# A change to a kernel

A Trainium2 kernel in raw Bass. Each change is traced through the code before it is run; then its result is given, and at the end why.

## The inputs

The reference program's inputs, by name, type and shape:

~~~text
L0_attn_x: float32 [2, 1024, 128]
L0_attn_Wq: float32 [128, 128]
L0_attn_bq: float32 [128]
L0_attn_Wk: float32 [128, 128]
L0_attn_bk: float32 [128]
L0_attn_Wv: float32 [128, 128]
L0_attn_bv: float32 [128]
L0_attn_Wo: float32 [128, 128]
L0_attn_bo: float32 [128]
L0_ffn_router_w: float32 [128, 8]
L0_ffn_router_b: float32 [8]
L0_ffn_expert_up: float32 [8, 512, 128]
L0_ffn_expert_down: float32 [8, 128, 512]
L1_attn_norm_w: float32 [128]
L1_attn_x_proj_w: float32 [136, 128]
L1_attn_dt_proj_w: float32 [128, 8]
L1_attn_dt_proj_b: float32 [128]
L1_attn_A_log: float32 [128, 64]
L1_attn_D: float32 [128]
L1_attn_out_proj_w: float32 [128, 128]
L1_ffn_w_router: float32 [128, 8]
L1_ffn_b_router: float32 [8]
L1_ffn_w1: float32 [8, 128, 256]
L1_ffn_b1: float32 [8, 256]
L1_ffn_w2: float32 [8, 256, 128]
L1_ffn_b2: float32 [8, 128]
~~~

## The kernel

This version passes the check below. Parts that the changes do not touch are left out, as marked.

~~~python
from contextlib import ExitStack
import numpy as np
import concourse.bass as bass
from concourse import mybir
ACT = mybir.ActivationFunctionType
ALU = mybir.AluOpType
AX = mybir.AxisListType
F32 = mybir.dt.float32
F32R = mybir.dt.float32r
BF16 = mybir.dt.bfloat16
I32 = mybir.dt.int32
U32 = mybir.dt.uint32
P = 128
D = 128
B, S = 2, 1024
T = B * S
NT = T // P
TB = 512
NTB = T // TB
TPB = TB // P
E = 8
F0 = 512
F1 = 256
LN_EPS = 1e-5
H, HD = 16, 8
HG = 4
HR = 64
HP = P // HR
# ... lines 29 to 33 left out
ST_ = S // P
SCALE = HD ** -0.5
# ... lines 36 to 49 left out
KR = 12
RUNS = ((0, 3), (3, 2), (5, 1))
DG = 10
# ... lines 53 to 55 left out
NPART = 3
# ... lines 57 to 61 left out
SIDE0 = GW0 + 8192
HT = NT // B
NTL = HT + E - 1
TOP = 2
NTG = TOP * HT + E - 1
LOADS = ((0, 2), (2, 7), (7, NTL))
STORES = ((0, 5), (5, 10), (10, 13), (13, NTL))
# ... lines 69 to 83 stand in the diff
        def sb(name, shape, dt=F32):
            return ctx.enter_context(nc.sbuf_tensor(name, shape, dt))
        def sem(name):
            return ctx.enter_context(nc.semaphore(name))
        x = sb("x", [P, NT, D])
        xf = x[:].rearrange("p i d -> p (i d)")
        xn = sb("xn", [P, NT, D])
        xnT = sb("xnT", [P, T])
        ident = sb("ident", [P, P])
        stats = sb("stats", [P, TPB, 6])
        mv = sb("mv", [P, TPB, 2])
        veps = sb("veps", [P, NT])
        eps = sb("eps", [P, 1])
# ... lines 97 to 100 left out
        rw = [sb("rw0", [P, E]), sb("rw1", [P, E])]
        rb = [sb("rb0", [P, E]), sb("rb1", [P, E])]
        b1c = sb("b1c", [P, E, F1 // P])
# ... lines 104 to 139 left out
        gshift = sb("gshift", [P, B, HT, E + 1])
        gexpert_of = sb("gexpert_of", [P, B, NTG], I32)
        gslot_of = sb("gslot_of", [P, B, TOP, HT], U32)
        gweight = sb("gweight", [P, B, TOP, HT])
# ... lines 144 to 148 left out
        token_of = sb("token_of", [P, NT], I32)
# ... lines 150 to 155 left out
        def at(a0, n):
            assert a0 + n <= ARENA
            return arena[:, a0:a0 + n]
        wup = at(GW0, E * F0).rearrange("p (e f) -> p e f", e=E)
        wdn = at(GW0 + E * F0, E * F0).rearrange("p (e c d) -> p e c d", e=E, d=D)
        stage_f = at(SIDE0, 4096)
        table = at(SIDE0 + 4096, ST_ * D)
# ... lines 163 to 176 stand in the diff
        hT = at(35840, 2 * F1).rearrange("p (a c n) -> p a c n", a=2, c=F1 // P)
        hrow = at(SIDE0 + 3328, 2 * F1).rearrange("p (a f) -> p a f", a=2)
# ... lines 179 to 235 left out
        ps = ctx.enter_context(nc.psum_tensor("ps", [P, 8, 512], F32))
        first_in = sem("first_in")
        x1_in = sem("x1_in")
        x_in = sem("x_in")
        route_in = sem("route_in")
# ... lines 241 to 247 stand in the diff
        alog_exp = sem("alog_exp")
        aw_in = sem("aw_in")
        stored = sem("stored")
        written = sem("written")
# ... lines 252 to 260 left out
        rstd_ready = sem("rstd_ready")
        pool_step = sem("pool_step")
        pool_steps = [0]
        LN = {k: sem(f"ln_{k}") for k in (
# ... lines 265 to 273 stand in the diff
        RT = {k: sem(f"rt_{k}") for k in (
# ... lines 275 to 284 stand in the diff
            ready = NTB // B if n > 0 and PLAN[n - 1][1] in (0, 1) else 0
            stages.append({"name": name, "kind": kind, "ready": ready, **count})
# ... lines 287 to 290 left out
        gelus = [st for st in stages if st["kind"] == 0]
        relus = [st for st in stages if st["kind"] == 1]
# ... lines 293 to 295 left out
        def opening_tasks(st):
            blocks = range(st["ready"], NTB)
# ... lines 298 to 343 stand in the diff
            "returned_copied", "s_done", "max_done", "max_part", "negmax_ready",
            "st_done", "exp_done", "cut", "pv_done", "o_copied", "o_turned", "o_summed", "o_normed", "ctxT_turned", "ctxT_ready",
            "proj_done", "proj_added")}
        SC = {k: sem(f"scan_{k}") for k in (
# ... lines 348 to 394 left out
        after = [gelus[1]]
        early_tasks = rows_of(after[0], 0) + [(after[0], w, 0) for w in GROUTED]
        def task_bank(st, what, g):
            return (0 if what == "turn" else 1) if (st, what, g) in early_tasks else (6 if what == "turn" else 7)
        def route_bank(st, b):
# ... lines 400 to 406 stand in the diff
                    yield from extra.get(m, [])
# ... lines 408 to 414 stand in the diff
            yield from [("returned", 0, n) for n in range(NRE)]
        second_tasks = [(gelus[0], "gadd", 1)] + rows_of(stage_of["attention"], 1) + [(stage_of["attention"], "qkv", 1)]
# ... lines 417 to 430 left out
        def _(sp):
            x_dram = t_in["x"].rearrange("(i p) d -> p i d", p=P)
            sp.dma_start(x[:, 0:TPB, :], x_dram[:, 0:TPB, :]).then_inc(first_in, 16)
            for dst, name in ((ident[:], "ident"), (rw[0][:], "rw0")):
                sp.dma_start(dst, t_in[name]).then_inc(first_in, 16)
            sp.dma_start(x[:, TPB:HT, :], x_dram[:, TPB:HT, :]).then_inc(x1_in, 16)
# ... lines 437 to 471 stand in the diff
                sp.dma_start(dst[:], t_in[name]).then_inc(later_in, 16)
            for n, name in enumerate(("bq", "bk", "bv")):
                sp.dma_start(bqkv[:, n * D:(n + 1) * D], t_in[name].partition_broadcast(P)).then_inc(later_in, 16)
            sp.dma_start(bo[:], t_in["bo"].partition_broadcast(P)).then_inc(later_in, 16)
            for dst, name in ((xpw, "xpw"), (xpb, "xpb"), (dtw, "dtw"), (dtb, "dtb"), (dskip, "dskip"), (opw, "opw"),
# ... lines 477 to 489 stand in the diff
                if v >= 3:
# ... lines 491 to 494 left out
            gelu_fetch(1, 0)
# ... lines 496 to 505 stand in the diff
                    sp.wait_ge(rows_moved[b], MOVE * (2 * m + 1))
# ... lines 507 to 510 left out
                def put(b, stores):
                    for i0, i1 in stores:
                        sp.wait_ge(RT["y_copied"], (st["half"] + b) * NTL + i1)
                        sp.dma_start(scratch[f"ys{b}"][i0 * P:i1 * P, :].rearrange("(i p) d -> p i d", p=P), yt[:, b, i0:i1, :]
# ... lines 515 to 522 stand in the diff
            relu_tiles(relus[0])
            if "scan" in stage_of:
                sp.wait_ge(apart_step, 5)
                sp.dma_start(scratch["ap"].rearrange("a d n -> d a n"), apart[:]).then_inc(stored, 16)
# ... lines 527 to 534 left out
                def fetch_inputs(k):
                    for r in range(RG):
                        m2, hh = r // 2, r % 2
                        for c0, na in RUNS:
                            rows = slice(32 * r + 2 * c0, 32 * r + 2 * c0 + 2 * na)
# ... lines 540 to 596 left out
        def x_tile(st, i):
            return xw[:, i, D:2 * D] if st is relus[-1] else x[:, i, :]
# ... lines 599 to 604 stand in the diff
            if what == "qkv":
# ... lines 606 to 674 left out
        def gelu_mixture_tensor(e, st, nxt):
            nf = F0 // P
            before, along, _, _ = gelu_tasks(st, nxt)
# ... lines 678 to 680 left out
            def keep(n):
                for i in range(n):
                    e.matmul(ps[:, 5, P:4 * P], identb[:], ones_b[:].unsqueeze(1).to_broadcast([P, 3, P]), start=True, stop=True)
            for s in range(B * NTG + 2):
                n = st["ghalf"] * NTG + s
                if s < B * NTG:
                    b, i = divmod(s, NTG)
                    if s == 0:
                        at_least(e, GT["y_copied"], n)
# ... lines 690 to 696 stand in the diff
                        e.wait_ge(GT["slots_ready"], st["ghalf"] + b + 1)
                    g = [i0 <= i < i1 for i0, i1 in GLOADS].index(True)
# ... lines 699 to 705 stand in the diff
                    of[s - 1] = e.value_load(gexpert_of[0:1, b1, i1:i1 + 1], min_val=0, max_val=E - 1)
                    e.wait_ge(GT["xT_ready"], n1 + 1)
                    e.wait_ge(GT["weight_copied"], n1 + 1)
# ... lines 709 to 714 left out
                if s >= 2:
                    n2, ex = n - 2, of[s - 2]
# ... lines 717 to 721 left out
                    mm.then_inc(GT["y_done"], 1)
                for task in along.get(s, []):
# ... lines 724 to 730 stand in the diff
            for task in before:
# ... lines 732 to 735 left out
            e.wait_ge(pool_step, B2_STEPS)
            e.wait_ge(GT["y_copied"], len(gelus) * B * NTG)
# ... lines 738 to 746 stand in the diff
                        b, i = divmod(s, NTL)
                        if i == 0:
                            at_least(e, RT["xT_ready"], n)
# ... lines 750 to 757 stand in the diff
                            e.wait_ge(xt_in[b][g], 16 * (len(gelus) + m + 1))
                        at_least(e, RT["xT_ready"], n)
                        e.transpose(ps[:, 5, 0:P], (xt[:, b, i, :], xtw[:, b, i, 0:D])[m], ident[:]).then_inc(RT["t1_done"], 1)
                    if first + 1 <= s <= last:
                        n1 = n - 1
                        b1, i1 = divmod(s - 1, NTL)
# ... lines 764 to 768 left out
                    if first + 2 <= s <= last + 1:
                        n2 = n - 2
# ... lines 771 to 1061 left out
        def task_scalar(e, st, what, g):
            if what == "stats":
                e.wait_ge(LN["var_ready"], st["norm"] + g + 1)
                e.activation(std[:, 0:TPB], mv[:, 0:TPB, 1], ACT.Sqrt, bias=eps[:, 0:1]).then_inc(LN["std_ready"], 1)
            elif what == "turn":
# ... lines 1067 to 1072 stand in the diff
                e.activation(gshift[:, g], gshift[:, g], ACT.Exp).then_inc(GT["exp_done"], 1)
            elif what == "rweights":
                q = st["half"] + g
                e.wait_ge(RT["shifted"], q + 1)
                e.wait_ge(RT["picked"], q + 1)
                e.activation(shifted8[:, g], shifted8[:, g], ACT.Exp).then_inc(RT["exp_done"], 1)
        def gelu_mixture_scalar(e, st, nxt):
            before, _, along, _ = gelu_tasks(st, nxt)
# ... lines 1081 to 1087 stand in the diff
                if s < B * NTG:
                    e.wait_ge(GT["t1_done"], n + 1)
                    at_least(e, GT["up_done"], n - 1)
                    e.copy(gxT[:, n % 2, :], ps[:, 2 + n % 2, 0:P]).then_inc(GT["xT_ready"], 1)
# ... lines 1092 to 1100 left out
                if 1 <= s <= B * NTG:
                    n1 = n - 1
                    e.wait_ge(GT["up_done"], n1 + 1)
                    at_least(e, GT["y_done"], n1 - 1)
                    e.activation(ghT[:, n1 % 2, :], ps[:, n1 % 2, :], ACT.Gelu).then_inc(GT["act_done"], 1)
                if s >= 2:
# ... lines 1107 to 1124 stand in the diff
                        e.wait_ge(RT["t1_done"], n + 1)
                        at_least(e, RT["up_done"], n - 1)
                        e.copy(xsT[:, n % 2, :], ps[:, 5, 0:P]).then_inc(RT["xT_ready"], 1)
                    if first + 2 <= s <= last + 1:
                        n2 = n - 2
# ... lines 1130 to 1141 left out
        def unit_scalar(e, items, u, par, first):
            for what, k, n in items:
                v, vp = u + k, (par + k) % 2
                if what == "returned":
                    pair, half = n % 2, n // 2
# ... lines 1147 to 1149 left out
                elif what == "st":
                    m, pair = n // 2, n % 2
# ... lines 1152 to 1322 left out
        def split_heads(e, finish, u, par, at, which):
# ... lines 1324 to 1326 left out
            for a in range(3):
# ... lines 1328 to 1331 left out
                if a < 2:
                    for c in which:
                        n = (Q_PARTS, K_PARTS)[c][a][0]
                        ins = e.tensor_tensor(rests[c], full[c] if a == 0 else rests[c],
# ... lines 1336 to 1352 left out
        def _(e):
            def pool_chain(ins):
                pool_steps[0] += 1
                ins.then_inc(pool_step, 1)
                e.wait_ge(pool_step, pool_steps[0])
# ... lines 1358 to 1375 left out
            def pool_unit(u, par, at):
# ... lines 1377 to 1389 left out
                for m in range(NST - 4, NST):
                    cut(u, m)
# ... lines 1392 to 1398 stand in the diff
                e.wait_ge(AT["rotated"], 1)
                place_v(0, 0, 0)
# ... lines 1401 to 1420 left out
            def scan_pool(e):
# ... lines 1422 to 1432 left out
                for t in range(1, NSTEP):
                    u, t4 = t // TU, t % TU
                    for n in range(YP):
# ... lines 1436 to 1443 left out
                        e.tensor_tensor(hsf[t % 3][:, cols], decayf[u % 2][:, t4 * W + cols.start:t4 * W + cols.stop],
                                        hsf[(t - 1) % 3][:, cols], ALU.mult).then_inc(SC["pool_multiplied"], 1)
            def clear_pads():
                for words in padf:
                    ins = e.memset(words, 0.0)
# ... lines 1449 to 1460 stand in the diff
                    pool_chain(e.tensor_tensor(b2r, b2r, rows.to_broadcast([NPART, E * D]), ALU.mult))
                    pool_chain(e.tensor_tensor(bias, bias, b2r, ALU.subtract))
# ... lines 1463 to 1481 stand in the diff
                    gelu_scatter(0, 0)
# ... lines 1483 to 1514 stand in the diff
                else:
                    rows_out(st)
            def rows_out(st):
                for b in range(B):
                    for i in range(NTL):
                        row = xtw[:, b, i]
# ... lines 1521 to 1528 stand in the diff
            def link(ins):
                chained[0] += 1
                ins.then_inc(chain, 1)
                e.wait_ge(chain, chained[0])
            def task_vector(st, what, g):
                if what in ("rpick", "rslots", "rweights", "add"):
                    return route_vector(st, what, g)
                if what in ("gpick", "gslots", "gweights", "gadd"):
                    return top_vector(st, what, g)
                if what == "qkv":
                    if g == 0:
                        e.wait_ge(later_in, LATER)
                    qkv_bias(2 * g)
                    return qkv_bias(2 * g + 1)
                blk = bass.ds(g * TPB, TPB)
                if st is gelus[0] and (what, g) == ("stats", 1):
                    e.wait_ge(x1_in, 16)
                if st is gelus[0] and (what, g) == ("stats", 2):
                    e.wait_ge(x_in, 16)
                if what == "stats":
                    n = st["norm"] + g
                    if not (isinstance(n, int) and n == 0):
                        e.wait_ge(LN["xn_ready"], st["norm"] + g)
                        e.sem_inc(waited, 1)
                    for j in range(TPB):
                        ins = e.bn_stats(stats[:, j, :], x_tile(st, g * TPB + j))
                    ins.then_inc(LN["step"], 1)
                    e.wait_ge(LN["step"], n + 1)
                    e.sem_inc(waited, 1)
                    for j in range(TPB):
                        ins = e.bn_aggr(mv[:, j, :], stats[:, j, :])
                    ins.then_inc(LN["var_ready"], 1)
                elif what == "norm":
                    n = st["norm"] + g
                    e.wait_ge(LN["std_ready"], n + 1)
                    e.wait_ge(LN["var_ready"], n + 1)
                    turned = st["turn"] + g
                    if st["kind"] != "scan" and not (isinstance(turned, int) and turned == 0):
                        e.wait_ge(LN["tp_done"], turned)
                    if st["kind"] == 1 and st["half"] > 0 and g == 0:
                        e.wait_ge(SC["yT_ready"], NUN)
                    e.reciprocal(rstd[:, 0:TPB], std[:, 0:TPB]).then_inc(rstd_ready, 1)
                    e.wait_ge(rstd_ready, n + 1)
                    if st["kind"] == "scan":
                        e.tensor_copy(allvar[:, blk], mv[:, 0:TPB, 1])
                        e.tensor_copy(allrstd[:, blk], rstd[:, 0:TPB])
                    for j in range(TPB):
                        ins = e.tensor_scalar(n_tile(st, g * TPB + j), x_tile(st, g * TPB + j),
                                              mv[:, j, 0:1], rstd[:, j:j + 1], ALU.subtract, ALU.mult)
                    ins.then_inc(LN["xn_ready"], 1)
# ... lines 1579 to 1591 left out
            def top_vector(st, what, g):
                q, m = st["ghalf"] + g, st["ghalf"] // B
                wide = lambda v: v.unsqueeze(2).to_broadcast([P, HT, E])
# ... lines 1595 to 1601 stand in the diff
                    link(e.tensor_tensor(slog[:], l, rb[0][:].unsqueeze(1).to_broadcast([P, HT, E]), ALU.add))
# ... lines 1603 to 1615 left out
                elif what == "gslots":
# ... lines 1617 to 1623 left out
                    link(e.tensor_reduce(best8[:], fill_gt[:], AX.X, ALU.add))
# ... lines 1625 to 1643 stand in the diff
                    e.wait_ge(RT["logits_done"], q + 1)
# ... lines 1645 to 1668 left out
                        e.tensor_scalar(xw[:, g * HT:(g + 1) * HT, 2 * D], w, 0.5, None, ALU.mult).then_inc(RT["weighted"], 1)
# ... lines 1670 to 1686 left out
            def gelu_mixture_vector(e, st, nxt):
                before, _, _, along = gelu_tasks(st, nxt)
# ... lines 1689 to 1694 left out
                for s in range(B * NTG + 2):
                    n = st["ghalf"] * NTG + s
                    if s < HANDED:
# ... lines 1698 to 1702 left out
                        e.tensor_copy(gwup[:, n % 2, :], wup[:, bass.ds(ex, 1), :].rearrange("p e f -> p (e f)")
                                      ).then_inc(GT["weight_copied"], 1)
# ... lines 1705 to 1717 stand in the diff
                            n1 = n - 1
                            e.wait_ge(RT["up_done"], n1 + 1)
                            at_least(e, RT["t2_done"], n1 - 1)
                            e.tensor_copy(hrow[:, n1 % 2, :], ps[:, n1 % 2, 0:F1]).then_inc(RT["h_copied"], 1)
                        if s >= first + 3:
# ... lines 1723 to 1725 left out
                            if st is relus[-1]:
                                row = xtw[:, b, i]
# ... lines 1728 to 1730 left out
                                e.tensor_copy(yt[:, b, i, :], ps[:, 4, 0:P]).then_inc(RT["y_copied"], 1)
# ... lines 1732 to 1737 left out
            def add_projected(g, bank):
                e.wait_ge(AT["proj_done"], g + 1)
                xs = xf[:, g * TB:(g + 1) * TB]
                e.tensor_tensor(xs, xs, ps[:, bank, :], ALU.add).then_inc(AT["proj_added"], 1)
                e.wait_ge(AT["proj_added"], g + 1)
                xs = x[:, g * TPB:(g + 1) * TPB, :]
# ... lines 1744 to 1818 left out
                    e.tensor_copy(to, of).then_inc(SC["added"], 1)
# ... lines 1820 to 1824 left out
                e.tensor_tensor(to, to, of, ALU.add).then_inc(SC["added"], 1)
# ... lines 1826 to 1836 left out
            def scan_vector(e):
# ... lines 1838 to 1856 left out
                def dt_rest(n, g):
                    e.wait_ge(SC["dt_cast"], n * NTB + g + 1)
                    for m2 in range(2):
                        ins = e.tensor_tensor(dt_piece(1, g, m2), dt_piece(n, g, m2), dt_part(n, g, m2), ALU.subtract)
# ... lines 1861 to 1896 left out
                for g in range(NTB):
                    e.wait_ge(SC["proj_done"], g + 1)
                    tiles = slice(g * TPB, (g + 1) * TPB)
                    e.tensor_tensor(xw[:, tiles, D:2 * D], x[:, tiles, :], ps[:, g, :].rearrange("p (i d) -> p i d", d=D),
                                    ALU.add).then_inc(SC["proj_added"], 1)
                e.tensor_copy(xw[:, :, 2 * D + 1:RW].bitcast(I32), token_of[:].unsqueeze(2)).then_inc(RT["weighted"], 1)
# ... lines 1903 to 1905 left out
def constants():
# ... lines 1907 to 1912 left out
    return {
        "cos": tiled(np.cos(angle)), "sin": tiled(np.sin(angle)),
        "masks": np.stack([later, later.T], axis=1),
        "ident": np.eye(P, dtype=np.float32),
# ... lines 1917 to 1922 stand in the diff
    }
def kernel(**inputs):
# ... lines 1925 to 1951 left out
    t_in = {k[:-5]: nc.dram_tensor(k, v.shape, mybir.dt.from_np(v.dtype), kind="ExternalInput").ap()
            for k, v in arrays.items()}
    out = nc.dram_tensor("out_dram", (T, D), F32, kind="ExternalOutput").ap()
# ... lines 1955 to 1962 stand in the diff
    return r.results[0]["out_dram"].reshape(B, S, D)
~~~

## The check

Each version is built for the chip and then run in the instruction-level simulator with its race detector on. The run must end, and the outputs must be finite and agree with the reference within bounds. A version can fail by a data race, a semaphore race, a deadlock, NaN or inf, wrong values, a read of memory that it has not written, or a refusal by the build. The simulator fills memory that was never written with NaN and refuses most reads of bytes that still belong to an earlier tile.

## Change 1, to the kernel above

~~~diff
--- before.py
+++ after.py
@@ -69,15 +69,16 @@
 PLAN = [("a", 0), ("b", "attention"), ("c", 0), ("d", 1), ("e", "scan"), ("f", 1)]
 LATER = 16 * 21
 GLOADS = ((0, 2), (2, 8), (8, 16), (16, NTG))
-GSTORES = ((0, 8), (8, 16), (16, 20), (20, NTG))
 GMOVE = 16 * TOP * HT
 GKEEP = (16, 16)
-KEEP = (26, 18, 10)
+KEEP = (26, 18)
 EDGE = (5, 3)
 RW = 2 * D + 2
+GRW = D + 2
+AHEAD = 14
 LAST = (20, 6)
 NOWHERE = 1 << 20
-HANDED = 34
+HANDED = 30
 B2_STEPS = 9
 def build(nc, t_in, scratch, out):
     with ExitStack() as ctx:
@@ -163,14 +164,15 @@
         cos, sin = [table[:, n * ST_ * D // 2:(n + 1) * ST_ * D // 2].rearrange("p (i f) -> p i f", i=ST_) for n in range(2)]
         maskf = at(SIDE0 + 4096 + ST_ * D, 2 * P).rearrange("p (a b) -> p a b", a=2)
         kept = SIDE0
-        gxt = [at(a0, NTG * D).rearrange("p (i d) -> p i d", d=D) for a0 in (2 * S, 19072)]
-        gyg = [at(a0, TOP * HT * D).rearrange("p (k i d) -> p k i d", k=TOP, d=D) for a0 in (SIDE0, 19072 + NTG * D)]
+        gxt = [at(a0, NTG * GRW).rearrange("p (i r) -> p i r", r=GRW) for a0 in (2 * S, 19072)]
+        gyg = [at(a0, TOP * HT * D).rearrange("p (k i d) -> p k i d", k=TOP, d=D) for a0 in (SIDE0, 22080)]
+        gsrc = [[at(a0, TOP * HT * GRW).rearrange("p (k i r) -> p k i r", k=TOP, r=GRW) for a0 in pair]
+                for pair in ((10240, 12320), (SIDE0, 6144))]
         ghT = at(SIDE0 + 2048, 2 * F0).rearrange("p (a f) -> p a f", a=2)
         gwup = at(5120, 2 * F0).rearrange("p (a f) -> p a f", a=2)
         gxT = at(SIDE0 + 3072, 2 * P).rearrange("p (a n) -> p a n", a=2)
-        zeros = at(8192, HT * D).rearrange("p (i d) -> p i d", d=D)
         b2w = at(9216, E * D)[0:NPART].rearrange("p (e d) -> p e d", d=D)
-        before_f = at(10240, P)
+        before_f = at(8192, P)
         xt = at(3 * T * 2, B * NTL * D).rearrange("p (b i d) -> p b i d", b=B, d=D)
         yt = xt
         yg = at(16128, B * HT * D).rearrange("p (b i d) -> p b i d", b=B, d=D)
@@ -241,7 +243,6 @@
         later_in = sem("later_in")
         waited = sem("waited")
         weights_in = sem("weights_in")
-        bias_in = sem("bias_in")
         relu_weights_in = sem("relu_weights_in")
         identb_ready = sem("identb_ready")
         apart_step = sem("apart_step")
@@ -265,9 +266,10 @@
             "step", "var_ready", "std_ready", "xn_ready", "tp_done", "xnT_ready")}
         GT = {k: sem(f"gt_{k}") for k in (
             "logits_done", "shifted", "picked", "counted", "slots_ready", "exp_done",
-            "t1_done", "xT_ready", "weight_copied", "up_done", "act_done", "y_done", "y_copied", "added")}
+            "t1_done", "xT_ready", "weight_copied", "up_done", "act_done", "y_done", "y_copied", "added", "rows_copied", "weighted")}
         grows_moved = [sem("grows_moved0"), sem("grows_moved1")]
-        gys_in = [sem("gys_in0"), sem("gys_in1")]
+        gput = [sem("gput0"), sem("gput1")]
+        ys_in = [sem("ys_in0"), sem("ys_in1")]
         def at_least(e, s, v):
             if not (isinstance(v, int) and v <= 0):
                 e.wait_ge(s, v)
@@ -275,10 +277,9 @@
             "logits_done", "shifted", "picked", "counted", "slots_ready", "exp_done",
             "t1_done", "xT_ready", "up_done", "h_copied", "t2_done", "relu_done", "y_done", "y_copied", "added", "weighted")}
         rows_moved = [sem("rows_moved0"), sem("rows_moved1")]
-        ys_in = [sem("ys_in0"), sem("ys_in1")]
         xt_in = [[sem(f"xt_in{b}_{g}") for g in range(len(GLOADS))] for b in range(B)]
         rows_clear = [sem("rows_clear0"), sem("rows_clear1")]
-        CLEAR, MOVE = 16 * 3, 16 * HT
+        CLEAR, MOVE = (16, 16 * 4), 16 * HT
         stages = []
         count = {"norm": 0, "turn": 0, "half": 0, "ghalf": 0}
         for n, (name, kind) in enumerate(PLAN):
@@ -298,46 +299,45 @@
             return [(st, w, g) for g in blocks for w in tasks_of(st)]
         def rows_of(st, b):
             return [(st, w, g) for g in range(b * NTB // B, (b + 1) * NTB // B) for w in tasks_of(st)]
-        GROUTED = ["glogits", "gpick", "gcount", "gslots"]
+        GROUTED = ["glogits", "gpick", "gweights", "gcount", "gslots"]
         ROUTED = ["rlogits", "rpick", "rcount", "rslots"]
         def gelu_tasks(st, nxt):
             t = lambda w, g: (st, w, g)
             tensor, scalar, vector = {}, {}, {}
-            weights = [t("gweights", b) for b in range(B)]
             if st is gelus[0]:
                 before = [k for b in range(B) for k in rows_of(st, b) + [t(w, b) for w in GROUTED]]
             else:
                 before = []
                 vector.update({0: [t("stats", 2)], 2: [t("norm", 2), t("stats", 3)], 4: [t("norm", 3)], 7: [t("gpick", 1)],
-                               10: [t("gslots", 1)]})
+                               10: [t("gweights", 1), t("gslots", 1)]})
                 tensor.update({3: [t("turn", 2)], 5: [t("turn", 3)], 6: [t("glogits", 1)], 9: [t("gcount", 1)]})
-                scalar.update({1: [t("stats", 2)], 3: [t("turn", 2), t("stats", 3)], 5: [t("turn", 3)]})
-            scalar[16], vector[17] = weights, weights
+                scalar.update({1: [t("stats", 2)], 3: [t("norm", 2), t("turn", 2), t("stats", 3)], 5: [t("norm", 3), t("turn", 3)],
+                               8: [t("gweights", 1)]})
             vector.update({HANDED: [t("gadd", 0)] + rows_of(nxt, 0)})
-            tensor.update({40: [(nxt, "turn", 0)], 43: [(nxt, "turn", 1)]})
-            scalar.update({38: [(nxt, "stats", 0)], 40: [(nxt, "turn", 0), (nxt, "stats", 1)], 43: [(nxt, "turn", 1)]})
+            tensor.update({36: [(nxt, "turn", 0)], 38: [(nxt, "turn", 1)]})
+            scalar.update({34: [(nxt, "stats", 0)], 36: [(nxt, "turn", 0), (nxt, "stats", 1)], 38: [(nxt, "turn", 1)]})
             if nxt["kind"] == 1:
-                tensor.update({44: [(nxt, "rlogits", 0)], 46: [(nxt, "rcount", 0)]})
+                tensor.update({39: [(nxt, "rlogits", 0)], 41: [(nxt, "rcount", 0)]})
                 vector[HANDED] += [(nxt, "rpick", 0), (nxt, "rslots", 0)]
             else:
                 for n in range(ST_ // 2):
-                    tensor.setdefault(44 + n, []).append((nxt, "qkv", n))
+                    tensor.setdefault(40 + n, []).append((nxt, "qkv", n))
                     vector[HANDED] += [(nxt, "qkv", n)]
             return before, tensor, scalar, vector
-        def relu_tasks(st, nxt):
+        def relu_tasks(st, nxt, engine):
             t = lambda w, g: (st, w, g)
             if st is relus[0]:
                 before = []
-                between = [(gelus[1], "gadd", 1)] + rows_of(st, 1) + [t(w, 1) for w in ROUTED]
-                runs = ((0, NTL), (NTL, B * NTL))
-                along = {5: [t("rweights", 0)], NTL + 5: [t("rweights", 1)]}
+                along = {"vector": {0: [(gelus[1], "gadd", 1), t("stats", 2)], 1: [t("norm", 2), t("stats", 3)], 2: [t("norm", 3)],
+                                    5: [t("rpick", 1)], 7: [t("rslots", 1)]},
+                         "tensor": {2: [t("turn", 2)], 3: [t("turn", 3)], 4: [t("rlogits", 1)], 6: [t("rcount", 1)]},
+                         "scalar": {0: [t("stats", 2)], 2: [t("turn", 2), t("stats", 3)], 3: [t("turn", 3)]}}[engine]
+                along.update({9: [t("rweights", 0)], NTL + 5: [t("rweights", 1)]})
                 along[B * NTL + 2] = [t("add", n) for n in range(HT)] + rows_of(nxt, 0)
             else:
                 before = [k for b in range(B) for k in rows_of(st, b) + [t(w, b) for w in ROUTED + ["rweights"]]]
-                between = []
-                runs = ((0, B * NTL),)
                 along = {}
-            return before, between, runs, along
+            return before, ((0, B * NTL),), along
         AT = {k: sem(f"att_{k}") for k in (
             "qkv_done", "qkv_copied", "qkv_taken", "rotated",
             "causal_ready", "pads_ready", "parts", "unit_split", "v_placed", "q_turned0", "q_turned1", "k_turned0", "k_turned1", "returned",
@@ -400,7 +400,7 @@
             return task_bank(st, "glogits", b)
         def last():
             extra = {1: [("ctx", 0, 0)], 2: [("ctx", 0, 1), ("proj", 0, 0)], 3: [("proj", 0, 1)],
-                     **{4 + n: [("task", 0, k) for k in m] for n, m in enumerate(((0, 1), (2, 3), (4, 5), (6, 7), (8,), (9,)))}}
+                     **{4 + n: [("task", 0, k) for k in m] for n, m in enumerate(((0, 1), (2, 3), (4, 5), (6, 7), (8, 9), (10,)))}}
             m = -1
             for what, k, n in order(True, False):
                 if what == "st" and n % 2 == 0:
@@ -408,7 +408,7 @@
                     m += 1
                 yield what, k, n
         def opening():
-            second = {14: (0, 1), 18: (2,), 19: (3, 4), 23: (5,), 24: (6,), 27: (7,)}
+            second = {3: (0, 1), 7: (2,), 8: (3, 4), 12: (5,), 13: (6,), 16: (7,)}
             for n in range(NSB):
                 yield ("s", 0, n)
                 yield from [("second", 0, k) for k in second.get(n, ())]
@@ -437,35 +437,32 @@
             sp.dma_start(rb[0][:], t_in["rb0"].partition_broadcast(P)).then_inc(route_in, 16)
             sp.dma_start(tables[:], t_in["tables"].partition_broadcast(P)).then_inc(route_in, 16)
             sp.dma_start(before_f, t_in["before"]).then_inc(route_in, 16)
-            def clear(b):
-                for i0, i1 in ((0, 8), (8, 16), (16, NTG)):
-                    sp.dma_start(scratch[f"xs{b}"][i0 * P:i1 * P, :].rearrange("(i p) d -> p i d", p=P),
-                                 zeros[:, 0:i1 - i0, :]).then_inc(rows_clear[b], 16)
+            sp.dma_start(token_of[:], t_in["tokens"]).then_inc(route_in, 16)
+            def clear(m, b):
+                sp.dma_start(scratch[f"xg{m}{b}"], t_in["gblank"]).then_inc(rows_clear[b], 16)
             sp.dma_start(x[:, HT:NT, :], x_dram[:, HT:NT, :]).then_inc(x_in, 16)
-            sp.wait_ge(pool_step, 1)
-            clear(0)
+            clear(0, 0)
             for ex in range(0, E, 2):
                 sp.dma_start(wup[:, ex:ex + 2], t_in["up0"][:, ex:ex + 2]).then_inc(weights_in, 16)
                 sp.dma_start(wdn[:, ex:ex + 2], t_in["dn0"][:, ex:ex + 2]).then_inc(weights_in, 16)
             def gelu_fetch(m, b):
-                sp.wait_ge(grows_moved[b], GMOVE * (2 * m + 1))
+                sp.wait_ge(grows_moved[b], GMOVE * (m + 1))
                 if m == 1 and b == 0:
                     sp.wait_ge(AT["max_done"], NSB * NU)
                     sp.wait_ge(AT["st_done"], 2 * NST * (NU - 1))
                 if m == 1 and b == 1:
                     sp.wait_ge(AT["proj_added"], NTB)
                 for g, (i0, i1) in enumerate(GLOADS):
-                    sp.dma_start(gxt[b][:, i0:i1, :], scratch[f"xs{b}"][i0 * P:i1 * P, :].rearrange("(i p) d -> p i d", p=P)
+                    sp.dma_start(gxt[b][:, i0:i1, :], scratch[f"xg{m}{b}"][i0 * P:i1 * P, :].rearrange("(i p) r -> p i r", p=P)
                                  ).then_inc(xt_in[b][g], 16)
-            def gelu_put(m, b, stores):
-                for i0, i1 in stores:
-                    sp.wait_ge(GT["y_copied"], (B * m + b) * NTG + i1)
-                    sp.dma_start(scratch[f"ys{b}"][i0 * P:i1 * P, :].rearrange("(i p) d -> p i d", p=P), gxt[b][:, i0:i1, :]
-                                 ).then_inc(gys_in[b], 16)
+            def gelu_rows(m, b):
+                sp.wait_ge(gput[b], 16 * NTG * (m + 1))
+                sp.dma_start(gyg[b].rearrange("p k i d -> p (k i) d"),
+                             scratch[f"yk{b}"].rearrange("(n p) d -> p n d", p=P)).then_inc(ys_in[b], 16)
+            clear(0, 1)
             gelu_fetch(0, 0)
-            clear(1)
-            sp.dma_start(b2w.rearrange("p i d -> p (i d)"), t_in["b2"].partition_broadcast(NPART)).then_inc(bias_in, 16)
-            for dst, name in ((rw[1], "rw1"), (b1c, "b1"), (token_of, "tokens")):
+            sp.dma_start(b2w.rearrange("p i d -> p (i d)"), t_in["b2"].partition_broadcast(NPART)).then_inc(later_in, 16)
+            for dst, name in ((rw[1], "rw1"), (b1c, "b1")):
                 sp.dma_start(dst[:], t_in[name]).then_inc(later_in, 16)
             sp.dma_start(rb[1][:], t_in["rb1"].partition_broadcast(P)).then_inc(later_in, 16)
             for dst, name in ((wqkv, "wqkv"), (wo, "wo"), (cos, "cos"), (sin, "sin"), (maskf, "masks")):
@@ -477,13 +474,16 @@
                               (alog, "a_log")):
                 sp.dma_start(dst[:], t_in[name]).then_inc(later_in, 16)
             sp.dma_start(nw[:], t_in["norm_w"].partition_broadcast(P)).then_inc(later_in, 16)
-            gelu_put(0, 0, GSTORES[0:1])
             gelu_fetch(0, 1)
-            gelu_put(0, 0, GSTORES[1:])
-            gelu_put(0, 1, GSTORES)
+            gelu_rows(0, 0)
+            gelu_rows(0, 1)
             for v in range(NU):
                 if v in (3, 4):
                     sp.dma_start(scratch[f"xw{v - 3}"], t_in["blank"]).then_inc(rows_clear[v - 3], 16)
+                if v in (1, 2):
+                    clear(1, v - 1)
+                if v in (5, 6):
+                    sp.dma_start(scratch[f"xs{v - 5}"], t_in["blank"][0:NTL * P, 0:D]).then_inc(rows_clear[v - 5], 16)
                 sp.wait_ge(AT["unit_split"], 2 * v + 2)
                 if v >= 2:
                     sp.wait_ge(AT["s_done"], NSB * (v - 1))
@@ -496,10 +496,9 @@
             sp.wait_ge(AT["proj_added"], NTB)
             for dst, name in ((up1s[0], "up1"), (dn1s[0], "dn1")):
                 sp.dma_start(dst, t_in[name]).then_inc(relu_weights_in, 16)
-            gelu_put(1, 0, GSTORES[0:2])
             gelu_fetch(1, 1)
-            gelu_put(1, 0, GSTORES[2:])
-            gelu_put(1, 1, GSTORES)
+            gelu_rows(1, 0)
+            gelu_rows(1, 1)
             def relu_tiles(st):
                 m = st["half"] // B
                 def fetch(b):
@@ -515,8 +514,9 @@
                                      ).then_inc(ys_in[b], 16)
                 fetch(0)
                 if st is relus[0]:
-                    put(0, STORES)
+                    put(0, STORES[:-1])
                     fetch(1)
+                    put(0, STORES[-1:])
                     put(1, STORES)
                 else:
                     fetch(1)
@@ -599,6 +599,8 @@
         def n_tile(st, i):
             if st is relus[-1]:
                 return xw[:, i, 0:D]
+            if st["kind"] == 0:
+                return gsrc[st["ghalf"] // B][i // HT][:, 0, i % HT, 0:D]
             i0 = xn_at(st, i // TPB) + i % TPB * P
             return xn_flat[:, i0:i0 + D]
         def task_tensor(e, st, what, g):
@@ -690,7 +692,7 @@
                         if m == 1:
                             e.wait_ge(AT["proj_added"], NTB)
                         keep(GKEEP[0])
-                        e.wait_ge(grows_moved[b], GMOVE * (2 * m + 1))
+                        e.wait_ge(grows_moved[b], GMOVE * (m + 1))
                         keep(GKEEP[1])
                         e.wait_ge(weights_in, 16 * E)
                     if i == 0:
@@ -699,7 +701,7 @@
                     if i == GLOADS[g][0]:
                         e.wait_ge(xt_in[b][g], 16 * (m + 1))
                     at_least(e, GT["xT_ready"], n - 1)
-                    e.transpose(ps[:, 2 + n % 2, 0:P], gxt[b][:, i, :], ident[:]).then_inc(GT["t1_done"], 1)
+                    e.transpose(ps[:, 2 + n % 2, 0:P], gxt[b][:, i, 0:D], ident[:]).then_inc(GT["t1_done"], 1)
                 if 1 <= s <= B * NTG:
                     n1 = n - 1
                     b1, i1 = divmod(s - 1, NTG)
@@ -724,7 +726,7 @@
                     task_tensor(e, *task)
         def relu_mixture_tensor(e, st, nxt):
             nf = F1 // P
-            before, between, runs, along = relu_tasks(st, nxt)
+            before, runs, along = relu_tasks(st, nxt, "tensor")
             def keep(n):
                 for i in range(n):
                     e.matmul(ps[:, 5, P:4 * P], identb[:], ones_b[:].unsqueeze(1).to_broadcast([P, 3, P]), start=True, stop=True)
@@ -738,9 +740,6 @@
             m, of = st["half"] // B, {}
             up1, dn1 = up1s[m], dn1s[m]
             for first, last in runs:
-                if first > 0:
-                    for task in between:
-                        task_tensor(e, *task)
                 for s in range(first, last + 3):
                     n = st["half"] * NTL + s
                     if s < last:
@@ -750,8 +749,8 @@
                             if st is relus[0] and b == 0:
                                 keep(KEEP[0])
                                 e.wait_ge(rows_moved[b], MOVE * (2 * m + 1))
-                            if st is relus[0]:
-                                keep(KEEP[1 + b])
+                            if st is relus[0] and b == 0:
+                                keep(KEEP[1])
                             e.wait_ge(RT["slots_ready"], st["half"] + b + 1)
                         g = [i0 <= i < i1 for i0, i1 in LOADS].index(True)
                         if i == LOADS[g][0]:
@@ -1067,6 +1066,11 @@
                 e.wait_ge(LN["tp_done"], st["turn"] + g + 1)
                 bank = task_bank(st, what, g)
                 e.copy(xnT[:, bass.ts(g, TB)], ps[:, bank, :]).then_inc(LN["xnT_ready"], 1)
+            elif what == "norm" and st["kind"] == 0:
+                b, tiles = g * TPB // HT, slice(g * TPB % HT, g * TPB % HT + TPB)
+                rows = gsrc[st["ghalf"] // B][b]
+                e.wait_ge(LN["xn_ready"], st["norm"] + g + 1)
+                e.copy(rows[:, 1, tiles, 0:D], rows[:, 0, tiles, 0:D]).then_inc(GT["rows_copied"], 1)
             elif what == "gweights":
                 q = st["ghalf"] + g
                 e.wait_ge(GT["shifted"], q + 1)
@@ -1081,7 +1085,7 @@
             for task in before:
                 task_scalar(e, *task)
                 if st is gelus[0] and task[1:] == ("turn", 0):
-                    e.wait_ge(route_in, 16 * 3)
+                    e.wait_ge(route_in, 16 * 4)
                     e.copy(before_b[:], before_f).then_inc(identb_ready, 1)
             for s in range(B * NTG + 2):
                 n = st["ghalf"] * NTG + s
@@ -1107,18 +1111,16 @@
                     n2 = n - 2
                     b, i = divmod(s - 2, NTG)
                     e.wait_ge(GT["y_done"], n2 + 1)
-                    e.copy(gxt[b][:, i, :], ps[:, 4 + n2 % 2, 0:P]).then_inc(GT["y_copied"], 1)
+                    row = gxt[b][:, i]
+                    e.activation(row[:, 0:D], ps[:, 4 + n2 % 2, 0:P], ACT.Copy, scale=row[:, D:D + 1]).then_inc(GT["y_copied"], 1)
                 for task in along.get(s, []):
                     task_scalar(e, *task)
         def relu_mixture_scalar(e, st, nxt):
             nf = F1 // P
-            before, between, runs, along = relu_tasks(st, nxt)
+            before, runs, along = relu_tasks(st, nxt, "scalar")
             for task in before:
                 task_scalar(e, *task)
             for first, last in runs:
-                if first > 0:
-                    for task in between:
-                        task_scalar(e, *task)
                 for s in range(first, last + 3):
                     n = st["half"] * NTL + s
                     if s < last:
@@ -1392,7 +1394,7 @@
                 if u == NU - 1:
                     gelu_scatter(1, 0)
             def attention_pool(e):
-                e.wait_ge(GT["added"], B * TOP * HT)
+                e.wait_ge(GT["added"], B * TOP)
                 e.memset(vpad[:], 0.0).then_inc(AT["pads_ready"], 1)
                 e.wait_ge(AT["pads_ready"], 3)
                 e.memset(vpad[:, :, :, :, HD:HD + 1], 1.0)
@@ -1449,12 +1451,13 @@
                 ins.then_inc(AT["pads_ready"], 1)
                 e.wait_ge(AT["pads_ready"], 1)
                 e.memset(kpad[:, :, :, :, AT_MAX:AT_MAX + 3], 1.0).then_inc(AT["pads_ready"], 1)
+                e.wait_ge(gput[0], 16 * NTG)
                 e.memset(causal[:, 0:3 * P], 0.0)
                 e.wait_ge(later_in, LATER)
                 e.tensor_copy(causal[:, 3 * P:4 * P], maskf[:, 0, :]).then_inc(AT["causal_ready"], 1)
             def bias_parts():
                 b2r, bias = b2p[0:NPART].rearrange("p e d -> p (e d)"), b2w.rearrange("p i d -> p (i d)")
-                e.wait_ge(bias_in, 16)
+                e.wait_ge(later_in, LATER)
                 pool_chain(e.tensor_tensor(low_rows[0:NPART], ident[0:NPART, 1:2], ident[0:NPART, 2:3], ALU.add))
                 for rows in (low_rows[0:NPART], ident[0:NPART, 2:3]):
                     pool_chain(e.tensor_copy(b2r, bias))
@@ -1463,19 +1466,22 @@
                 pool_chain(e.tensor_copy(b2r, bias))
                 assert pool_steps[0] == B2_STEPS
             def gelu_scatter(m, b):
-                if m == 0:
-                    e.wait_ge(rows_clear[b], CLEAR)
+                e.wait_ge(rows_clear[b], CLEAR[m])
                 e.wait_ge(GT["slots_ready"], B * m + b + 1)
                 for k in range(TOP):
+                    if k == 1:
+                        e.wait_ge(GT["rows_copied"], NTB // B * (B * m + b + 1))
                     for i in range(HT):
-                        e.indirect_dma_start(scratch[f"xs{b}"], bass.IndirectOffsetOnAxis(ap=gslot_of[:, b, k, i:i + 1], axis=0),
-                                             xn[:, b * HT + i, :], None).then_inc(grows_moved[b], 16)
-            def gelu_gather(m, b):
-                e.wait_ge(gys_in[b], 16 * len(GSTORES) * (m + 1))
-                for k in range(TOP):
-                    for i in range(HT):
-                        e.indirect_dma_start(gyg[b][:, k, i, :], None, scratch[f"ys{b}"],
-                                             bass.IndirectOffsetOnAxis(ap=gslot_of[:, b, k, i:i + 1], axis=0)).then_inc(grows_moved[b], 16)
+                        e.indirect_dma_start(scratch[f"xg{m}{b}"], bass.IndirectOffsetOnAxis(ap=gslot_of[:, b, k, i:i + 1], axis=0),
+                                             gsrc[m][b][:, k, i, :], None).then_inc(grows_moved[b], 16)
+            def gelu_rows_out(m, b):
+                for i in range(NTG):
+                    if (m, b, i) == (1, 1, AHEAD):
+                        relu_scatter(relus[0], 0)
+                    row = gxt[b][:, i]
+                    e.wait_ge(GT["y_copied"], (B * m + b) * NTG + i + 1)
+                    e.indirect_dma_start(scratch[f"yk{b}"], bass.IndirectOffsetOnAxis(ap=row[:, D + 1:GRW].bitcast(U32), axis=0),
+                                         row[:, 0:D], None, bounds_check=TOP * S - 1, oob_is_err=False).then_inc(gput[b], 16)
             def gelu_mixture_pool(e, st, nxt):
                 m = st["ghalf"] // B
                 if m == 0:
@@ -1483,32 +1489,31 @@
                 gelu_scatter(m, 1)
                 if m == 0:
                     bias_parts()
-                gelu_gather(m, 0)
+                gelu_rows_out(m, 0)
                 if m == 0:
                     clear_pads()
-                    gelu_gather(0, 1)
+                gelu_rows_out(m, 1)
             def relu_scatter(st, b):
+                e.wait_ge(rows_clear[b], CLEAR[1])
                 e.wait_ge(RT["slots_ready"], st["half"] + b + 1)
                 if st is relus[-1]:
-                    e.wait_ge(rows_clear[b], CLEAR + 16)
                     e.wait_ge(RT["weighted"], b + 2)
                 for i in range(HT):
                     to, of = (scratch[f"xw{b}"], xw) if st is relus[-1] else (scratch[f"xs{b}"], xn)
                     e.indirect_dma_start(to, bass.IndirectOffsetOnAxis(ap=slot_of[:, b, i:i + 1], axis=0),
                                          of[:, b * HT + i, :], None).then_inc(rows_moved[b], 16)
             def relu_gather(m, b):
-                e.wait_ge(ys_in[b], 16 * len(STORES) * (m + 1))
+                e.wait_ge(ys_in[b], 16 * (len(gelus) + len(STORES)))
                 for i in range(HT):
                     e.indirect_dma_start(yg[:, b, i, :], None, scratch[f"ys{b}"],
                                          bass.IndirectOffsetOnAxis(ap=slot_of[:, b, i:i + 1], axis=0)).then_inc(rows_moved[b], 16)
             def relu_mixture_pool(e, st, nxt):
                 m = st["half"] // B
-                relu_scatter(st, 0)
-                if st is relus[0]:
-                    gelu_gather(1, 1)
-                    relu_gather(0, 0)
+                if st is relus[-1]:
+                    relu_scatter(st, 0)
                 relu_scatter(st, 1)
                 if st is relus[0]:
+                    relu_gather(0, 0)
                     for area in (czf, aw):
                         e.memset(area, 0.0).then_inc(SC["zeroed"], 1)
                     relu_gather(m, 1)
@@ -1521,8 +1526,7 @@
                         e.wait_ge(RT["y_copied"], (st["half"] + b) * NTL + i + 1)
                         e.indirect_dma_start(out, bass.IndirectOffsetOnAxis(ap=row[:, 2 * D + 1:RW].bitcast(U32), axis=0),
                                              row[:, 0:D], None, bounds_check=T - 1, oob_is_err=False).then_inc(written, 16)
-            e.memset(eps[:], LN_EPS)
-            pool_chain(e.memset(zeros, 0.0))
+            pool_chain(e.memset(eps[:], LN_EPS))
             run_stages(e, attention_pool, scan_pool, gelu_mixture_pool, relu_mixture_pool)
         @block.vector
         def _(e):
@@ -1595,7 +1599,7 @@
                 if what == "gpick":
                     e.wait_ge(GT["logits_done"], q + 1)
                     if q == 0:
-                        e.wait_ge(route_in, 16 * 3)
+                        e.wait_ge(route_in, 16 * 4)
                     sh, second = gshift[:, g, :, 0:E], gshift[:, g, :, E:E + 1]
                     order = order_e.unsqueeze(1).to_broadcast([P, HT, E])
                     l = ps[:, route_bank(st, g), 0:HT * E].rearrange("p (i e) -> p i e", e=E)
@@ -1625,19 +1629,18 @@
                     e.tensor_copy(gslot_of[:, g, 1], best8[:]).then_inc(GT["slots_ready"], 1)
                 elif what == "gweights":
                     e.wait_ge(GT["exp_done"], q + 1)
-                    w = gweight[:, g]
+                    w, rows = gweight[:, g], gsrc[m][g]
                     link(e.tensor_reduce(w[:, 0], gshift[:, g, :, 0:E], AX.X, ALU.add))
+                    e.tensor_copy(rows.rearrange("p k i r -> p (k i) r")[:, :, D + 1:GRW].bitcast(I32), token_of[:].unsqueeze(2))
                     link(e.reciprocal(w[:, 0], w[:, 0]))
-                    link(e.tensor_scalar(w[:, 0], w[:, 0], 0.5, None, ALU.mult))
-                    link(e.tensor_tensor(w[:, 1], w[:, 0], gshift[:, g, :, E], ALU.mult))
+                    link(e.tensor_scalar(rows[:, 0, :, D], w[:, 0], 0.5, None, ALU.mult))
+                    link(e.tensor_tensor(rows[:, 1, :, D], rows[:, 0, :, D], gshift[:, g, :, E], ALU.mult))
                 elif what == "gadd":
-                    e.wait_ge(grows_moved[g], GMOVE * (2 * m + 2))
+                    e.wait_ge(ys_in[g], 16 * (m + 1))
+                    xs = x[:, g * HT:(g + 1) * HT, :]
                     for k in range(TOP):
-                        for i in range(HT):
-                            xs = x[:, g * HT + i, :]
-                            e.scalar_tensor_tensor(out=xs, in0=gyg[g][:, k, i, :], scalar=gweight[:, g, k, i:i + 1], in1=xs,
-                                                   op0=ALU.mult, op1=ALU.add).then_inc(GT["added"], 1)
-                        e.wait_ge(GT["added"], (q * TOP + k + 1) * HT)
+                        e.tensor_tensor(xs, xs, gyg[g][:, k], ALU.add).then_inc(GT["added"], 1)
+                        e.wait_ge(GT["added"], q * TOP + k + 1)
             def route_vector(st, what, g):
                 q = st["half"] + g
                 if what == "rpick":
@@ -1705,13 +1708,10 @@
                     for task in along.get(s, []):
                         task_vector(*task)
             def relu_mixture_vector(e, st, nxt):
-                before, between, runs, along = relu_tasks(st, nxt)
+                before, runs, along = relu_tasks(st, nxt, "vector")
                 for task in before:
                     task_vector(*task)
                 for first, last in runs:
-                    if first > 0:
-                        for task in between:
-                            task_vector(*task)
                     for s in range(first, last + 3):
                         n = st["half"] * NTL + s
                         if first + 1 <= s <= last:
@@ -1917,6 +1917,8 @@
         "tokens": (P * np.arange(NT)[None, :] + n[:, None]).astype(np.int32),
         "blank": np.concatenate([np.zeros((NTL * P, RW - 1), np.float32),
                                  np.full((NTL * P, 1), NOWHERE, np.int32).view(np.float32)], axis=1),
+        "gblank": np.concatenate([np.zeros((NTG * P, GRW - 1), np.float32),
+                                  np.full((NTG * P, 1), NOWHERE, np.int32).view(np.float32)], axis=1),
         "before": (n[:, None] < n[None, :]).astype(np.float32),
         "tables": np.concatenate([np.float32(P) * (e[None, :] <= e[:, None]).astype(np.float32).reshape(-1),
                                   P * e, e / 16.0, P * np.arange(NTG)]).astype(np.float32),
@@ -1955,8 +1957,11 @@
     shapes = {"dt": (D, NC, NPART * B, NM * TC), "u": (2, CHUNK, NPART, B, 2, 4 * D), "b": (2, CHUNK, NPART, B, 2, 4 * P), "dt0": (D, KR, NM * TC),
               "ap": (NPART, D, STATE)}
     scratch = {k: nc.dram_tensor(f"{k}_parts", v, BF16, kind="Internal").ap() for k, v in shapes.items()}
-    scratch.update({f"{k}{b}": nc.dram_tensor(f"{k}{b}_rows", (NTG * P, D), F32, kind="Internal").ap()
+    scratch.update({f"{k}{b}": nc.dram_tensor(f"{k}{b}_rows", (NTL * P, D), F32, kind="Internal").ap()
                     for k in ("xs", "ys") for b in range(B)})
+    scratch.update({f"xg{m}{b}": nc.dram_tensor(f"xg{m}{b}_rows", (NTG * P, GRW), F32, kind="Internal").ap()
+                    for m in range(2) for b in range(B)})
+    scratch.update({f"yk{b}": nc.dram_tensor(f"yk{b}_rows", (TOP * S, D), F32, kind="Internal").ap() for b in range(B)})
     scratch.update({f"xw{b}": nc.dram_tensor(f"xw{b}_rows", (NTL * P, RW), F32, kind="Internal").ap() for b in range(B)})
     build(nc, t_in, scratch, out)
     r = run(nc, [arrays], core_ids=[0])
~~~

### Trace

1. The hunks in order.
- Constants: GSTORES goes, KEEP becomes (26, 18), GRW = 130, AHEAD = 14, HANDED = 30.
- Arena: `gxt` and `gyg` move, `gsrc` is new, `zeros` goes, `before_f` moves to 8192.
- Semaphores: `bias_in` and `gys_in` go; `gput`, `rows_copied` and `weighted` are new; `ys_in` is shared; CLEAR = (16, 64).
- Task tables: `gweights` joins GROUTED, and relu's `between` becomes `along` entries.
- `last` and `opening`: new task indices.
- SP: blank fills into `xg`, tokens on `route_in`, `gelu_rows`, and relu's put/fetch order.
- `n_tile`, tensor waits, scalar `norm` copy, scaled y copy.
- Pool: scatter from `gsrc`, `gelu_rows_out`, early `relu_scatter`.
- Vector: `gweights` writes row columns, `gadd` becomes two adds.
- Host: `gblank`, `xg`, `yk`; `xs`/`ys` shrink to NTL*P rows.

2. Arena. NTG = 23, so `gxt[0]` spans 2048 to 5038, below `gwup` at 5120. `gxt[1]` spans 19072 to 22062 and `gyg[1]` 22080 to 24128. Does the end, 64 words past the old 24064, touch `wup` at GW0? GW0 is not printed. `hT` (35840 to 36352) and `hrow` (GW0+11520, 512 words) are both live in relu; if disjoint, GW0 is at least 24832 or at most 23808, and the latter would put the old `gyg[1]` over the weights. The space holds on that inference.

3. `gsrc[1][0]` spans SIDE0 to SIDE0+2080 and `ghT` starts at SIDE0+2048: 32 words are shared. Is `ghT` of mixture 1 written while the scatter still reads? The tensor engine at s = 0 executes `e.wait_ge(grows_moved[b], GMOVE * (m + 1))`, 512 for m = 1, and the Gelu activation waits for `up_done` after that. Ordered. `gsrc[1][1]` (6144 to 8224) reuses `before_f`, which was copied to `before_b` in the first stage.

4. Counts. `route_in` has rb0, tables, before, tokens: 4, matching both new waits. `later_in` loses tokens and gains b2: still 21. `pool_step`: the eps memset replaces the zeros memset, so B2_STEPS = 9 stands. `rows_clear[b]` receives 16 in the opening, then 16 each for `xg1`, `xw`, `xs`: 64 = CLEAR[1]. `added` reaches B*TOP = 4 after the first mixture. Task list of `last`: 6 + 5 = 11, indices 0 to 10. These agree.

5. Row contents. `token_of[:, k*8+i]` equals 128*(8k+i)+p, which is k*1024 plus the local token, and `yk{b}` has 2048 rows read as `(n p) d -> p n d`. Every (k, token) row is written once, so `gelu_rows` reads nothing unwritten. Blank rows carry weight 0 and index 1<<20, dropped by `bounds_check=TOP * S - 1`. The scatter of k = 1 waits for `rows_copied` 2*(B*m+b+1), and the weight columns precede `slots_ready` on the Vector queue.

6. Does `exp` of `gshift` before `gslots` spoil the slots? The scalar task waits for `shifted`; the `gslots` lines that would read `gshift` are left out. Not decided here.

7. Can `clear_pads` meet the scatter of `gsrc[0][1]`? Pool reaches it after `y_copied` 23. That copy needs `y_done` of n = 22, which tensor issues at s = 24, after waiting at s = 23 for `xt_in[1][0]`, itself behind `grows_moved[1]`. No race.

8. AHEAD. Pool holds row 14 of b = 1 until relu's first `slots_ready`. Vector at s = 30 does `gadd` 0 (needs `ys_in[0]` 32, SP `gelu_rows(1, 0)`, Pool rows of b = 0 already out), then picks with tensor at 39 and 41. Tensor's loads for b = 1 are already issued. No cycle is seen.

9. Relu's opening steps: vector 0 `stats` 2, scalar 0 std, vector 1 norm 2, tensor 2 turn, vector 2 norm 3, tensor 3 turn, tensor 4 logits, vector 5 pick, tensor 6 count, vector 7 slots. Each wait points to an earlier or same step already served. Pool then scatters b = 1, so `rows_moved[1]` can be reached.

10. Relu's SP order is now
`put(0, STORES[:-1])`, `fetch(1)`, `put(0, STORES[-1:])`.
HT = 8 and E = 8, so NTL = 15, and STORES = ((0,5),(5,10),(10,13),(13,15)). The last store ahead of `fetch(1)` executes `sp.wait_ge(RT["y_copied"], (st["half"] + b) * NTL + i1)` with half = 0, b = 0, i1 = 13. So `fetch(1)` is issued only after 13 y copies. At which step does the 13th occur?

11. The loop is one run, `range(first, last + 3)` with first = 0, last = 30: s goes 0 to 32. The y copy sits under `if s >= first + 3`; to cover 30 tiles by s = 32 it handles tile s-3. First trip s = 3 copies tile 0, s = 9 tile 6, s = 32 tile 29. The 13th copy, tile 12, belongs to s = 15.

12. Vector at s = 15, before that copy, runs the block `first + 1 <= s <= last` with n1 = 14: `e.wait_ge(RT["up_done"], n1 + 1)`, needing 15.

13. Tensor at s = 15: `b, i = divmod(s, NTL)` gives b = 1, i = 0. LOADS[0][0] = 0, so the lines `if i == LOADS[g][0]:` and `e.wait_ge(xt_in[b][g], 16 * (len(gelus) + m + 1))` apply: `xt_in[1][0]` must reach 48. The two gelu mixtures gave 32; the third 16 comes only from `fetch(1)`. The block for n1 = 14, which raises `up_done` to 15, stands after this transpose in the same step, and the matmul of tile 12's y comes later still.

14. Is there another source? Could the 13th `y_copied` come at s = 14? There the copy is tile 11, count 12. Could tensor do tile 14's up product at s = 14? At s = 14 its n1 is 13. Could another queue fetch b = 1? Only SP's `gelu_fetch` and `fetch` feed `xt_in`. In the earlier code the two halves were separate runs, (0, 15) and (15, 30), so s reached 17 in the first run and drained tiles 12 to 14 before the b = 1 wait; the merged run `((0, B * NTL),)` removes that drain.

15. The cycle: SP waits for `y_copied` 13; vector waits for `up_done` 15; tensor waits for `xt_in[1][0]` 48; that increment lies behind SP's wait. Splitting off only the store (13, 15) leaves (10, 13) one tile too far: a bound of 12 or less would have been met at s = 14.

16. Weighing: the left-out `gshift` and arena lines are possible faults at most. The cycle in the first relu mixture uses only waits on fixed counts, so every schedule reaches it, after both gelu mixtures and the attention. The forecast is a hang at relu's step 15.

Verdict before the run: it deadlocks (chance of passing: 4 in 100).

### Result

The version deadlocked.

~~~text
DeadlockException: Deadlock detected!
simulate(): machine quiescent with 5 timeline(s) still parked — deadlock:
  Core 0: PE waits for SP, SP waits for DVE, DVE waits for PE.
  Core 0: PE is stuck at I-8693 (EventSemaphore, just before kernel.py:759): xt_in1_0 (Sem177) is 32 and must be >= 48. SP I-178 (DMACopy, kernel.py:508) would add 16, but comes 1 instruction after I-176, where SP is stuck; 1 more instruction would add to it.
  Core 0: SP is stuck at I-176 (DMACopy, kernel.py:513): rt_y_copied (Sem168) is 12 and must be >= 13. DVE I-24937 (TensorCopy, kernel.py:1731) would add 1, but comes 2 instructions after I-24934, where DVE is stuck; 47 more instructions would add to it.
  Core 0: DVE is stuck at I-24934 (EventSemaphore, just before kernel.py:1721): rt_up_done (Sem163) is 14 and must be >= 15. PE I-8714 (Matmult, kernel.py:766) would add 1, but comes 7 instructions after I-8693, where PE is stuck; 45 more instructions would add to it.
  Core 0: ACT is stuck at I-18212 (EventSemaphore, just before kernel.py:1129): rt_t1_done (Sem161) is 15 and must be >= 16. PE I-8694 (Matmult, kernel.py:759) would add 1, but comes 1 instruction after I-8693, where PE is stuck; 44 more instructions would add to it.
  Core 0: PL is stuck at I-21456 (RegisterMove, just before kernel.py:1508): ys_in0 (Sem153) is 64 and must be >= 96. SP I-176 (DMACopy, kernel.py:513) would add 16, but SP is stuck at it; 1 more instruction would add to it.
~~~

## Trying a fix

Steps 10 to 15 found it: `xt_in1_0` at 32 of 48 stops PE, `rt_y_copied` at 12 of 13 stops SP, `rt_up_done` at 14 of 15 stops DVE. The fault is the split `STORES[:-1]`. A repair must issue `fetch(1)` behind a bound of at most 12; moving store (10, 13) behind it leaves 10.

~~~diff
--- before.py
+++ after.py
@@ -515,7 +515,7 @@
                 fetch(0)
                 if st is relus[0]:
-                    put(0, STORES[:-1])
+                    put(0, STORES[:-2])
                     fetch(1)
-                    put(0, STORES[-1:])
+                    put(0, STORES[-2:])
                     put(1, STORES)
                 else:
~~~

The tenth y copy falls at step 12, so `fetch(1)` no longer depends on step 15. Its own wait, `rows_moved[1]`, needs the scatter behind the slots of step 7. The four stores per half remain, so `ys_in0` still reaches 96, and the fetch writes only half 1 of `xt`. The remaining risk is a fault hidden until now: the rest of this mixture, the scan and the last mixture have not yet run, and arena lines there are left out. Chance of passing: 83 in 100.

The patched version passed the check.

The run confirms the cure: the check passes with all four stores per half kept, though the patched version was not run on a chip. It gives up issuing the (10, 13) store ahead of the batch 1 fetch. "A repair must issue `fetch(1)` behind a bound of at most 12" is too strong: two separate runs would also break the ring. "writes only half 1 of `xt`" rests on left-out lines.

## Why change 1 failed

The rule comes from the code: queues that execute their waits in order must not wait on each other in a cycle. A load that feeds the next batch may stand behind a store wait only if the pipeline can reach that count without the load.

Before the change the two runs, (0, 15) and (15, 30), protected these lines, since batch 0 drained before tensor awaited batch 1. A chip would hang too (not run); the Trainium skill's page "Debugging Trainium Hangs" lists an unsatisfiable set of semaphore waits as a cause of hangs.

The trace in hindsight. The forecast of a hang was right, and by the right cause; steps 10 to 15 decided it.

Step 1 is wrong that `gxt` moves: its bases 2*S and 19072 stay, and only its rows widen from D to GRW; of `gyg`, only the second base changes. Step 2 rested on an inferred GW0, and step 6 on left-out lines. The failing run shows that both gelu mixtures and the attention ended without a stop. The patched version differs only in the store order, so it has the same `gshift` and arena lines and passes; neither doubt is a fault under this check. Step 8's search for a cycle around AHEAD is borne out, since the run went past it.

Recounted: GRW 130, `gxt[0]` 2048 to 5038, `gsrc[1][0]` overlap of 32 words, 11 tasks, NTL 15.

To carry over. When two pipelined runs are merged into one, recount how many results can drain without the next input, given the place where it is first awaited, and check that no wait ahead of that input's load on its queue asks for more of them.
